# A change to a kernel

A Trainium2 kernel in raw Bass for eight cores. Each change is traced through the code before it is run; then its result is given, and at the end why.

## The inputs

From the reference program:

~~~python
kernel_name = 'mk_seq_preln_d1_jaxref_1024_6810e4'
def setup_inputs(seed: int = 0):
    np.random.seed(seed)
    _w = jnp.asarray
    def _L0_attn_setup():
        import jax, jax.numpy as jnp
        import numpy as np
        D_MODEL = 1024
        N_HEAD = 16
        HEAD_DIM = D_MODEL // N_HEAD
        LN_EPS = 1e-05
        def _split_heads(y, B, T):
            return y.reshape(B, T, N_HEAD, HEAD_DIM).transpose(1, 0, 2, 3)
        def _layernorm(y, gamma, beta):
            mu = jnp.mean(y, axis=-1, keepdims=True)
            var = jnp.mean(jnp.square(y - mu), axis=-1, keepdims=True)
            return (y - mu) * jax.lax.rsqrt(var + LN_EPS) * gamma + beta
        key = jax.random.key(seed)
        ks = jax.random.split(key, 8)
        B, T = (2, 2048)
        s = 1.0 / np.sqrt(D_MODEL)
        x = jax.random.normal(ks[0], (B, T, D_MODEL), dtype=jnp.float32)
        Wq = jax.random.uniform(ks[1], (D_MODEL, D_MODEL), jnp.float32, -s, s)
        Wk = jax.random.uniform(ks[2], (D_MODEL, D_MODEL), jnp.float32, -s, s)
        Wv = jax.random.uniform(ks[3], (D_MODEL, D_MODEL), jnp.float32, -s, s)
        Wg = jax.random.uniform(ks[4], (D_MODEL, D_MODEL), jnp.float32, -s, s)
        Wo = jax.random.uniform(ks[5], (D_MODEL, D_MODEL), jnp.float32, -s, s)
        gamma = jnp.ones((D_MODEL,), jnp.float32)
        beta = jnp.zeros((D_MODEL,), jnp.float32)
        return {'x': x, 'Wq': Wq, 'Wk': Wk, 'Wv': Wv, 'Wg': Wg, 'Wo': Wo, 'gamma': gamma, 'beta': beta}
    _L0_attn_in = _L0_attn_setup()
    def _L0_ffn_setup():
        import jax, jax.numpy as jnp
        import numpy as np
        DIM = 1024
        HIDDEN = 3072
        SCALE = 1.0 / 127.0
        def _dequant(w_int, dtype):
            return w_int.astype(dtype) * jnp.asarray(SCALE, dtype)
        key = jax.random.key(seed)
        k_x, k_g, k_u, k_d = jax.random.split(key, 4)
        x = jax.random.normal(k_x, (4, 2048, DIM), dtype=jnp.float32)
        w_gate = jax.random.randint(k_g, (HIDDEN, DIM), -127, 128, dtype=jnp.int32)
        w_up = jax.random.randint(k_u, (HIDDEN, DIM), -127, 128, dtype=jnp.int32)
        w_down = jax.random.randint(k_d, (DIM, HIDDEN), -127, 128, dtype=jnp.int32)
        return {'x': x, 'w_gate': w_gate, 'w_up': w_up, 'w_down': w_down}
    _L0_ffn_in = _L0_ffn_setup()
    _d = {
        "L0_attn_x": _L0_attn_in["x"],
        "L0_attn_Wq": _L0_attn_in["Wq"],
        "L0_attn_Wk": _L0_attn_in["Wk"],
        "L0_attn_Wv": _L0_attn_in["Wv"],
        "L0_attn_Wg": _L0_attn_in["Wg"],
        "L0_attn_Wo": _L0_attn_in["Wo"],
        "L0_attn_gamma": _L0_attn_in["gamma"],
        "L0_attn_beta": _L0_attn_in["beta"],
        "L0_ffn_w_gate": _L0_ffn_in["w_gate"],
        "L0_ffn_w_up": _L0_ffn_in["w_up"],
        "L0_ffn_w_down": _L0_ffn_in["w_down"],
    }
    _x0 = _d["L0_attn_x"]
    _d["L0_attn_x"] = jax.random.normal(jax.random.fold_in(jax.random.key(seed), 1), (1, 16384, 1024), dtype=_x0.dtype)
    del _x0
    return _d
~~~

## The kernel

This version passes the check below.

~~~python
import numpy as np
import concourse.bass as bass
import concourse.mybir as mybir
from concourse.bass_utils import run_bass_kernel_spmd
F32 = mybir.dt.float32
BF16 = mybir.dt.bfloat16
I32 = mybir.dt.int32
AF = mybir.ActivationFunctionType
ALU = mybir.AluOpType
NCORES = 8
D = 1024
C = 64
TILE = 128
T_OWN = 2048
WU = 256
T_ALL = T_OWN + WU
HID = 3072
NHC = HID // TILE
SCL = 1.0 / 127.0
EPS = 1e-5
NW = 18
NT = [2, 4, 4, 4, 4]
TB = [0, 2, 6, 10, 14]
NG = 5
V_RING = 7
F_EARLY = 4
def group_of(w):
    return 0 if w < 2 else 1 + (w - 2) // 4
def place(w):
    return w if w < 2 else (w - 2) % 4
def projections(g):
    a, n = TB[g], NT[g]
    out = []
    for i in range(n):
        out += [("G", a + i, 0), ("G", a + i, 1)]
        if i:
            out += [("L", a + i - 1, 0), ("L", a + i - 1, 1)]
    out += [("V", a, 0), ("V", a, 1)]
    out += [("L", a + n - 1, 0), ("L", a + n - 1, 1), ("ec", g)]
    out += [("K", g, p) for p in range(8)]
    if g:
        out += [("Q", g, p) for p in range(8)]
    for i in range(1, n):
        out += [("V", a + i, 0), ("V", a + i, 1)]
    return out
def hidden_order():
    early = [(hc, t4) for t4 in range(3) for hc in range(F_EARLY)]
    late = [(hc, 3) for hc in range(F_EARLY)]
    rest = [(hc, t4) for hc in range(F_EARLY, NHC) for t4 in range(4)]
    return early, late, rest
def order():
    out = []
    tiles = ("G", "V", "K", "Q", "F")
    def take(queue, n):
        got = []
        while queue and n:
            got.append(queue.pop(0))
            n -= got[-1][0] in tiles
        while queue and queue[0][0] not in tiles and not n:
            got.append(queue.pop(0))
        return got
    for w in range(6):
        out += [("ln1", w), ("n1", w)]
    p0, p1 = projections(0), projections(1)
    g0 = [u for u in p0 if u[0] in "GL"]
    g1 = [u for u in p1 if u[0] in ("G", "L", "ec")]
    out += g0[:6] + g1[:2] + g0[6:] + g1[2:-3]
    k0 = [u for u in p0 if u[0] == "K"]
    out += [("ec", 0)] + k0[:2] + g1[-3:] + k0[2:]
    out += [("kt", 0), ("kt", 1)]
    out += [u for u in p0 if u[0] == "V"]
    rest = [u for u in p1 if u[0] == "K"] + [("kt", 2), ("kt", 3)] + [u for u in p1 if u[0] in "QV"]
    out += [("A", 0)] + take(rest, 3) + [("ln1", 6), ("n1", 6)] + take(rest, 1) + [("A", 1)]
    out += take(rest, 4) + [("ln1", 7), ("n1", 7)] + take(rest, 2) + [("wo",), ("xr", 2), ("xr", 3)]
    out += take(rest, 4) + [("ln1", 8), ("n1", 8)] + take(rest, 4) + [("ln1", 9), ("n1", 9)] + rest + [("vs", 2)]
    early, late, last = hidden_order()
    for g in range(1, NG):
        if g + 1 < NG:
            queue = projections(g + 1)
            if g + 1 == NG - 1:
                i = queue.index(("Q", NG - 1, 0))
                for n in range(8):
                    queue.insert(i + 1 + 2 * n, ("x2t", n))
                i = queue.index(("V", NW - 3, 0))
                for n in (8, 9):
                    queue.insert(i + 2 * (n - 8), ("x2t", n))
                queue[i:i] = [("wgu", hc) for hc in range(F_EARLY)]
            counts = [(2, 1, 2, 1, 2)] * 4
        else:
            queue = [("F", hc, t4, k) for hc, t4 in early for k in "gu"]
            counts = [(2, 1, 0, 1, 1), (2, 1, 0, 1, 1), (1, 1, 0, 1, 1), (1, 1, 0, 1, 1)]
        for i in range(4):
            w = TB[g] + i
            n = counts[i]
            out.append(("A", w))
            out += take(queue, n[0])
            out.append(("B", w))
            out += take(queue, n[1])
            if w + 8 < NW:
                out.append(("ln1", w + 8))
            out += take(queue, n[2])
            if w + 8 < NW:
                out.append(("n1", w + 8))
            out.append(("C", w))
            out += take(queue, n[3])
            out.append(("ln2", w))
            out += take(queue, n[4])
            out.append(("n2", w))
            if w + 2 < NW:
                out.append(("xr", w + 2))
        out += queue
    out += [("F", hc, t4, k) for hc, t4 in late for k in "gu"]
    for i, (hc, t4) in enumerate(last):
        if t4 == 0:
            out.append(("wgu", hc))
        out += [("F", hc, t4, "g"), ("F", hc, t4, "u")]
        if t4 == 2 and hc % 2 == 0 and hc // 2 - 2 < 8:
            out.append(("wd", hc // 2 - 2))
    out += [("rs", 0), ("rs", 1)]
    for ts in range(16):
        out += [("D", ts, 0), ("D", ts, 1)]
        if ts + 2 < 16:
            out.append(("rs", ts + 2))
    return out
class Own:
    def __init__(self, sem):
        self.n = {}
        self.last = (sem, 0)
    def saw(self, sem):
        self.n[sem.name] = self.n.get(sem.name, 0) + 1
        self.last = (sem, self.n[sem.name])
def build_program():
    nc = bass.Bass("TRN2", target_bir_lowering=False)
    xs = nc.dram_tensor("xs", [T_ALL, D], F32, kind="ExternalInput")
    wqT = nc.dram_tensor("wqT", [D, D], F32, kind="ExternalInput")
    wkT = nc.dram_tensor("wkT", [D, D], F32, kind="ExternalInput")
    wvT = nc.dram_tensor("wvT", [D, D], F32, kind="ExternalInput")
    wgT = nc.dram_tensor("wgT", [D, D], F32, kind="ExternalInput")
    woT = nc.dram_tensor("woT", [D, D], F32, kind="ExternalInput")
    gamT = nc.dram_tensor("gamT", [TILE, 8], F32, kind="ExternalInput")
    betT = nc.dram_tensor("betT", [TILE, 8], F32, kind="ExternalInput")
    wgi = nc.dram_tensor("wgi", [D, HID], I32, kind="ExternalInput")
    wui = nc.dram_tensor("wui", [D, HID], I32, kind="ExternalInput")
    wdi = nc.dram_tensor("wdi", [HID, D], I32, kind="ExternalInput")
    out = nc.dram_tensor("out", [T_OWN, D], F32, kind="ExternalOutput")
    x2d = nc.dram_tensor("x2d", [T_OWN, D], F32)
    a2d = nc.dram_tensor("a2d", [10 * TILE, D], BF16)
    tri = np.triu(np.ones((C, C), np.float32))
    maskt = nc.inline_tensor(np.tile(tri, (2, 8)), "mask_rep")
    tri2 = np.kron(np.eye(2, dtype=np.float32), tri)
    trit = nc.inline_tensor(tri2, "tri_two")
    onest = nc.inline_tensor(np.ones((TILE, TILE), np.float32), "ones_sq")
    KB = 1024
    BASE = 16512
    def at(name, cols, dtype, kb):
        return nc.alloc_sbuf_tensor_at(name, [TILE, cols], dtype, offset=int(BASE + kb * KB))
    s_wg = at("s_wg", 8 * D, BF16, 0)
    s_wk = at("s_wk", 8 * D, BF16, 16)
    s_wq = at("s_wq", 8 * D, BF16, 32)
    s_wv = at("s_wv", 8 * D, BF16, 48)
    s_wo = at("s_wo", 8 * D, BF16, 64)
    s_xT = [at(f"s_xT{i}", 4096, BF16, 80 + 8 * i) for i in range(2)]
    s_q = [at(f"s_q{i}", 4096, BF16, 96 + 8 * i) for i in range(2)]
    s_k = [at(f"s_k{i}", 4096, BF16, 112 + 8 * i) for i in range(2)]
    s_V = [at(f"s_V{i}", D, BF16, 128 + 2 * i) for i in range(V_RING)]
    s_VS = [at(f"s_VS{i}", D, BF16, 142 + 2 * i) for i in range(2)]
    s_km = [at(f"s_km{i}", D, BF16, 146 + 2 * i) for i in range(2)]
    s_x = [at(f"s_x{i}", D, F32, 150 + 4 * i) for i in range(2)]
    s_xn = [at(f"s_xn{i}", D, BF16, 158 + 2 * i) for i in range(2)]
    s_e = at("s_e", D, F32, 162)
    s_S = [at(f"s_S{i}", D, BF16, 166 + 2 * i) for i in range(2)]
    s_P = [at(f"s_P{i}", D, BF16, 170 + 2 * i) for i in range(2)]
    s_y = [at(f"s_y{i}", D, BF16, 174 + 2 * i) for i in range(2)]
    s_sq = at("s_sq", D, BF16, 178)
    s_h = [at(f"s_h{i}", 512, BF16, 180 + i) for i in range(3)]
    s_ht = at("s_ht", 512, F32, 183)
    s_xr = [at(f"s_xr{i}", D, F32, 185 + 4 * i) for i in range(2)]
    s_a2 = [at(f"s_a2{i}", D, BF16, 193 + 2 * i) for i in range(2)]
    s_mask = at("s_mask", 512, BF16, 197)
    s_bw = at("s_bw", D, BF16, 198)
    s_ec = [at(f"s_ec{i}", 64, F32, 200 + 0.25 * i) for i in range(2)]
    s_tri = at("s_tri", TILE, BF16, 200.5)
    s_ones = at("s_ones", TILE, BF16, 200.75)
    s_eps = at("s_eps", 1, F32, 202)
    s_gam = at("s_gam", 8, F32, 201)
    s_bet = at("s_bet", 8, F32, 201.0625)
    s_st = [at(f"s_st{i}", 32, F32, 201.125 + 0.125 * i) for i in range(6)]
    s_gb = at("s_gb", D, BF16, 170)
    s_bb = at("s_bb", D, BF16, 172)
    s_x2T = at("s_x2T", 16 * D, BF16, 0)
    s_wgu = [at(f"s_wgu{i}", 2048, BF16, 32 + 4 * i) for i in range(4)]
    s_hff = [at(f"s_hff{i}", 2048, BF16, 48 + 4 * i) for i in range(NHC)]
    s_wd = at("s_wd", NHC * D, BF16, 144)
    s_x2 = [at(f"s_x2{i}", D, F32, 192 + 4 * i) for i in range(2)]
    s_act = [at(f"s_act{i}", 512, F32, 203 + 2 * i) for i in range(2)]
    p_ring = [nc.alloc_psum_tensor(f"p_r{i}", [TILE, 512], F32) for i in range(3)]
    p_b = [nc.alloc_psum_tensor(f"p_b{i}", [TILE, 512], F32) for i in range(2)]
    p_s = [nc.alloc_psum_tensor(f"p_s{i}", [TILE, 512], F32) for i in range(2)]
    p_m = nc.alloc_psum_tensor("p_m", [TILE, 512], F32)
    S = nc.alloc_semaphore
    w_in = {n: S(f"w_{n}") for n in ("wg", "wk", "wv", "wq", "wo", "c")}
    x_in = [S(f"x_in{i}") for i in range(2)]
    xt_in = [S(f"xt_in{i}") for i in range(8)]
    kt_in = [S(f"kt_in{i}") for i in range(2)]
    xr_in = [S(f"xr_in{i}") for i in range(2)]
    x2_out = [S(f"x2_out{i}") for i in range(2)]
    a2_out = [S(f"a2_out{i}") for i in range(2)]
    x2t_in = [S(f"x2t_in{i}") for i in range(4)]
    wgu_in = [S(f"wgu_in{i}") for i in range(4)]
    wd_in = S("wd_in")
    rs_in = [S(f"rs_in{i}") for i in range(2)]
    o_out = [S(f"o_out{i}") for i in range(2)]
    pe_g, pe_l, pe_v, pe_k, pe_q = S("pe_g"), S("pe_l"), S("pe_v"), S("pe_k"), S("pe_q")
    pe_wo, pe_qk, pe_st, pe_y = S("pe_wo"), S("pe_qk"), S("pe_st"), S("pe_y")
    pe_ys, pe_o, pe_f, pe_d = S("pe_ys"), S("pe_o"), S("pe_f"), S("pe_d")
    a_e, a_S, a_E, a_v, a_y, a_si = S("a_e"), S("a_S"), S("a_E"), S("a_v"), S("a_y"), S("a_si")
    a_xn, a_a2, a_m, a_ry = S("a_xn"), S("a_a2"), S("a_m"), S("a_ry")
    v_m, v_s1, v_k, v_q, v_ec = S("v_m"), S("v_s1"), S("v_k"), S("v_q"), S("v_ec")
    v_wo, v_mask, v_add, v_h = S("v_wo"), S("v_mask"), S("v_add"), S("v_h")
    v_ys, v_o, v_s2, v_hff, v_res = S("v_ys"), S("v_o"), S("v_s2"), S("v_hff"), S("v_res")
    g_vs, g_sq, g_xb = S("g_vs"), S("g_sq"), S("g_xb")
    steps = order()
    RING = {"G": 1, "L": 1, "V": 1, "K": 1, "Q": 1, "F": 1, "D": 1, "C": 2, "wo": 4}
    bank = {}
    n_ring = 0
    for st in steps:
        for i in range(RING.get(st[0], 0)):
            bank[(*st, i)] = n_ring % 3
            n_ring += 1
    f_at = {}
    for st in steps:
        if st[0] == "F" and st[3] == "g":
            f_at[st[1:3]] = len(f_at)
    def real(w):
        return w - 2
    def turned(w):
        g, wl = group_of(w), place(w)
        return xt_in[4 * (g % 2) + wl], 16 * sum(NT[o] > wl for o in range(g % 2, g + 1, 2))
    def attention_over(e):
        e.wait_ge(pe_o, 32)
        e.wait_ge(a_a2, 16)
        e.wait_ge(x2_out[0], 16 * 8)
        e.wait_ge(x2_out[1], 16 * 8)
        e.wait_ge(x2t_in[3], 16 * 4)
        e.wait_ge(x2t_in[2], 16 * 4)
    def tensor_program(t):
        busy = [None, None, None]
        def ring(key):
            b = bank[key]
            if busy[b] is not None:
                t.wait_ge(*busy[b])
            return b
        for st in steps:
            kind = st[0]
            if kind == "G":
                w, hf = st[1:]
                g, wl = group_of(w), place(w)
                if w == 0 and hf == 0:
                    t.wait_ge(w_in["wg"], 16)
                if hf == 0:
                    t.wait_ge(*turned(w))
                b = ring((*st, 0))
                for j in range(8):
                    mm = t.matmul(p_ring[b][:], s_xT[g % 2][:, 512 * j + TILE * wl:512 * j + TILE * (wl + 1)],
                                  s_wg[:, D * j + 512 * hf:D * j + 512 * (hf + 1)],
                                  start=(j == 0), stop=(j == 7))
                mm.then_inc(pe_g, 1)
                busy[b] = (a_e, 2 * w + hf + 1)
            elif kind == "L":
                w, hf = st[1:]
                if w == 0 and hf == 0:
                    t.wait_ge(w_in["c"], 16 * 5)
                t.wait_ge(a_S, w + 1)
                b = ring((*st, 0))
                for q in range(4):
                    mm = t.matmul(p_ring[b][:, TILE * q:TILE * (q + 1)],
                                  s_S[w % 2][:, 512 * hf + TILE * q:512 * hf + TILE * (q + 1)],
                                  s_tri[:], start=True, stop=True)
                mm.then_inc(pe_l, 1)
                busy[b] = (a_E, 2 * (2 * w + hf + 1))
            elif kind == "V":
                w, hf = st[1:]
                g, wl = group_of(w), place(w)
                if w == 0 and hf == 0:
                    t.wait_ge(w_in["wv"], 16)
                b = ring((*st, 0))
                for j in range(8):
                    mm = t.matmul(p_ring[b][:], s_xT[g % 2][:, 512 * j + TILE * wl:512 * j + TILE * (wl + 1)],
                                  s_wv[:, D * j + 512 * hf:D * j + 512 * (hf + 1)],
                                  start=(j == 0), stop=(j == 7))
                mm.then_inc(pe_v, 1)
                busy[b] = (a_v, 2 * w + hf + 1)
            elif kind in ("K", "Q"):
                g, p = st[1:]
                n = NT[g] * TILE
                s_w, name = (s_wk, "wk") if kind == "K" else (s_wq, "wq")
                if p == 0 and g == (0 if kind == "K" else 1):
                    t.wait_ge(w_in[name], 16)
                b = ring((*st, 0))
                for j in range(8):
                    mm = t.matmul(p_ring[b][:, 0:n], s_w[:, D * j + TILE * p:D * j + TILE * (p + 1)],
                                  s_xT[g % 2][:, 512 * j:512 * j + n],
                                  start=(j == 0), stop=(j == 7))
                if kind == "K":
                    mm.then_inc(pe_k, 1)
                    busy[b] = (v_k, 8 * g + p + 1)
                else:
                    mm.then_inc(pe_q, 1)
                    busy[b] = (v_q, 8 * (g - 1) + p + 1)
            elif kind == "wo":
                t.wait_ge(w_in["wo"], 16)
                t.wait_ge(v_wo, 2)
                for i in range(4):
                    hf = i % 2
                    lhs = s_bb if i < 2 else s_gb
                    b = ring((*st, i))
                    for j in range(8):
                        mm = t.matmul(p_ring[b][:], lhs[:, TILE * j:TILE * (j + 1)],
                                      s_wo[:, D * j + 512 * hf:D * j + 512 * (hf + 1)],
                                      start=(j == 0), stop=(j == 7))
                    mm.then_inc(pe_wo, 1)
                    busy[b] = (v_wo, 3 + hf) if i < 2 else (v_wo, 4 + 8 * (hf + 1))
            elif kind == "A":
                w = st[1]
                g, wl, r = group_of(w), place(w), w - 2
                if w >= 2:
                    t.wait_ge(v_k, 8 * (g + 1))
                    t.wait_ge(v_q, 8 * g)
                    for par in range(2):
                        if r:
                            t.wait_ge(a_y, 2 * (r - 1) + par + 1)
                        for h in range(16):
                            hp, p = h % 2, h // 2
                            rows = slice(64 * hp, 64 * (hp + 1))
                            at_c = 512 * p + TILE * wl + C * par
                            at_k = 1024 * wl + TILE * p + C * par
                            mm = t.matmul(p_b[par][rows, C * p:C * (p + 1)],
                                          s_k[g % 2][rows, at_k:at_k + C],
                                          s_q[g % 2][rows, at_c:at_c + C], start=True, stop=True)
                        mm.then_inc(pe_qk, 1)
                t.wait_ge(kt_in[w % 2], 16 * (w // 2 + 1))
                t.wait_ge(a_v, 2 * (w + 1))
                for par in range(2):
                    if w:
                        t.wait_ge(v_add, 2 * (w - 1) + par + 1)
                    rows = slice(C * par, C * (par + 1))
                    for h in range(16):
                        hp, p = h % 2, h // 2
                        mm = t.matmul(p_s[par][64 * hp:64 * (hp + 1), C * p:C * (p + 1)],
                                      s_km[w % 2][rows, 64 * h:64 * (h + 1)],
                                      s_V[w % V_RING][rows, 64 * h:64 * (h + 1)], start=True, stop=True)
                    mm.then_inc(pe_st, 1)
            elif kind == "B":
                w = st[1]
                g, wl, r = group_of(w), place(w), w - 2
                t.wait_ge(g_vs, 2 * (r + 1))
                for par in range(2):
                    t.wait_ge(v_mask, 2 * r + par + 1)
                    t.wait_ge(v_h, 2 * w + par)
                    s_hc = s_h[(2 * w + par) % 3]
                    for h in range(16):
                        hp, p = h % 2, h // 2
                        rows = slice(64 * hp, 64 * (hp + 1))
                        out_ap = p_b[par][rows, C * p:C * (p + 1)]
                        s_v = s_V[w % V_RING] if hp == par else s_VS[w % 2]
                        t.matmul(out_ap, s_v[rows, 64 * h:64 * (h + 1)],
                                 s_P[w % 2][rows, 512 * par + C * p:512 * par + C * (p + 1)],
                                 start=True, stop=False)
                        at_c = 512 * p + TILE * wl + C * par
                        mm = t.matmul(out_ap, s_hc[rows, 64 * p:64 * (p + 1)],
                                      s_q[g % 2][rows, at_c:at_c + C], start=False, stop=True)
                    mm.then_inc(pe_y, 1)
            elif kind == "C":
                w = st[1]
                r = w - 2
                t.wait_ge(a_y, 2 * (r + 1))
                if r >= 8:
                    t.wait_ge(v_ys, r - 7)
                c0 = 2 * (r % 8)
                for j in range(8):
                    t.matmul(p_m[:, c0:c0 + 1], s_y[w % 2][:, TILE * j:TILE * (j + 1)], s_ones[:, 0:1],
                             start=(j == 0), stop=(j == 7))
                t.wait_ge(g_sq, r + 1)
                for j in range(8):
                    mm = t.matmul(p_m[:, c0 + 1:c0 + 2], s_sq[:, TILE * j:TILE * (j + 1)], s_ones[:, 0:1],
                                  start=(j == 0), stop=(j == 7))
                mm.then_inc(pe_ys, 1)
                if r == 0:
                    t.wait_ge(v_wo, 20)
                for hf in range(2):
                    b = ring((*st, hf))
                    for j in range(8):
                        mm = t.matmul(p_ring[b][:], s_y[w % 2][:, TILE * j:TILE * (j + 1)],
                                      s_wo[:, D * j + 512 * hf:D * j + 512 * (hf + 1)],
                                      start=(j == 0), stop=(j == 7))
                    mm.then_inc(pe_o, 1)
                    busy[b] = (v_o, 2 * r + hf + 1)
            elif kind == "F":
                hc, t4, what = st[1:]
                i = f_at[(hc, t4)]
                if what == "g" and t4 in (0, 3):
                    t.wait_ge(wgu_in[hc % 4], 32 * (hc // 4 + 1))
                if what == "g" and hc == 0:
                    t.wait_ge(x2t_in[t4], 64)
                b = ring((*st, 0))
                at_w = 0 if what == "g" else D
                for j in range(8):
                    mm = t.matmul(p_ring[b][:], s_wgu[hc % 4][:, at_w + TILE * j:at_w + TILE * (j + 1)],
                                  s_x2T[:, 2048 * j + 512 * t4:2048 * j + 512 * (t4 + 1)],
                                  start=(j == 0), stop=(j == 7))
                mm.then_inc(pe_f, 1)
                busy[b] = (a_si, i + 1) if what == "g" else (v_hff, i + 1)
            elif kind == "D":
                ts, hf = st[1:]
                if ts == 0 and hf == 0:
                    t.wait_ge(wd_in, 16 * 8)
                    t.wait_ge(v_hff, 4 * NHC)
                b = ring((*st, 0))
                for hc in range(NHC):
                    mm = t.matmul(p_ring[b][:], s_hff[hc][:, TILE * ts:TILE * (ts + 1)],
                                  s_wd[:, D * hc + 512 * hf:D * hc + 512 * (hf + 1)],
                                  start=(hc == 0), stop=(hc == NHC - 1))
                mm.then_inc(pe_d, 1)
                busy[b] = (v_res, 2 * ts + hf + 1)
    def vector_program(v):
        own = Own(v_m)
        def moments(src, st, sem):
            for hf in range(2):
                v.bn_stats(st[:, 6 * hf:6 * hf + 6], src[:, 512 * hf:512 * (hf + 1)]).then_inc(v_m, 1)
                own.saw(v_m)
            v.wait_ge(*own.last)
            v.bn_aggr(st[:, 12:14], st[:, 0:12]).then_inc(v_m, 1)
            own.saw(v_m)
            v.wait_ge(*own.last)
            v.tensor_scalar(st[:, 15:16], st[:, 12:13], -1.0, None, ALU.mult).then_inc(sem, 1)
            own.saw(sem)
        v.memset(s_h[0][:], 0.0).then_inc(v_m, 1)
        own.saw(v_m)
        v.memset(s_eps[:], EPS).then_inc(v_m, 1)
        own.saw(v_m)
        for st in steps:
            kind = st[0]
            if kind == "ln1":
                w = st[1]
                v.wait_ge(x_in[w % 2], 16 * (w // 2 + 1))
                if w >= 2:
                    v.wait_ge(a_xn, w - 1)
                moments(s_x[w % 2], s_st[w % 2], v_s1)
            elif kind == "ec":
                g = st[1]
                n = NT[g]
                v.wait_ge(a_E, 4 * (TB[g] + n))
                v.tensor_copy(
                    s_ec[g % 2][:, 0:16 * n].rearrange("p (c q) -> p c q", q=8),
                    s_q[g % 2][:].rearrange("p (q c o) -> p c q o", q=8, o=C)[:, 0:2 * n, :, C - 1]).then_inc(v_ec, 1)
                own.saw(v_ec)
            elif kind in ("K", "Q"):
                g, p = st[1:]
                n = NT[g] * TILE
                b = bank[(*st, 0)]
                if kind == "K":
                    buf = s_k[g % 2]
                    v.wait_ge(pe_k, 8 * g + p + 1)
                    if p == 0:
                        v.wait_ge(a_E, 4 * (TB[g] + NT[g]))
                    part = buf[:].rearrange("p (w q t) -> p w q t", q=8, t=TILE)[:, 0:NT[g], p, :]
                    v.tensor_tensor(part, p_ring[b][:, 0:n].rearrange("p (w t) -> p w t", t=TILE),
                                    part, ALU.mult).then_inc(v_k, 1)
                    own.saw(v_k)
                else:
                    buf = s_q[g % 2]
                    v.wait_ge(pe_q, 8 * (g - 1) + p + 1)
                    if p == 0:
                        v.wait_ge(v_ec, g + 1)
                    v.tensor_tensor(buf[:, 512 * p:512 * p + n], p_ring[b][:, 0:n],
                                    buf[:, 512 * p:512 * p + n], ALU.mult).then_inc(v_q, 1)
                    own.saw(v_q)
            elif kind == "wo":
                v.wait_ge(w_in["c"], 16 * 5)
                for j in range(8):
                    ins = v.tensor_scalar(s_gb[:, TILE * j:TILE * (j + 1)], s_ones[:], s_gam[:, j:j + 1],
                                          1.0 / D, ALU.mult, ALU.mult)
                ins.then_inc(v_wo, 1)
                for j in range(8):
                    ins = v.tensor_scalar(s_bb[:, TILE * j:TILE * (j + 1)], s_ones[:], s_bet[:, j:j + 1],
                                          None, ALU.mult)
                ins.then_inc(v_wo, 1)
                for hf in range(2):
                    v.wait_ge(pe_wo, 1 + hf)
                    v.tensor_copy(s_bw[:, 512 * hf:512 * (hf + 1)],
                                  p_ring[bank[(*st, hf)]][:]).then_inc(v_wo, 1)
                for hf in range(2):
                    v.wait_ge(pe_wo, 3 + hf)
                    for j in range(8):
                        part = s_wo[:, D * j + 512 * hf:D * j + 512 * (hf + 1)]
                        v.scalar_tensor_tensor(part, part, s_gam[:, j:j + 1], p_ring[bank[(*st, 2 + hf)]][:],
                                               ALU.mult, ALU.subtract).then_inc(v_wo, 1)
                        own.saw(v_wo)
            elif kind == "A":
                w = st[1]
                g, wl, r = group_of(w), place(w), w - 2
                if w >= 2:
                    for par in range(2):
                        v.wait_ge(pe_qk, 2 * r + par + 1)
                        v.tensor_tensor(s_P[w % 2][:, 512 * par:512 * (par + 1)], p_b[par][:],
                                        s_mask[:], ALU.mult).then_inc(v_mask, 1)
                        own.saw(v_mask)
                for par in range(2):
                    ci = 2 * w + par
                    v.wait_ge(pe_st, ci + 1)
                    v.wait_ge(*((v_h, ci) if ci else own.last))
                    v.tensor_tensor(s_ht[:], p_s[par][:], s_h[ci % 3][:], ALU.add).then_inc(v_add, 1)
                    own.saw(v_add)
                    v.wait_ge(*own.last)
                    e0 = 8 * (2 * wl + par)
                    v.tensor_tensor(
                        s_h[(ci + 1) % 3][:].rearrange("p (q o) -> p q o", o=C),
                        s_ht[:].rearrange("p (q o) -> p q o", o=C),
                        s_ec[g % 2][:, e0:e0 + 8].unsqueeze(2).broadcast_to([TILE, 8, C]),
                        ALU.mult).then_inc(v_h, 1)
                    own.saw(v_h)
            elif kind == "C":
                w = st[1]
                r = w - 2
                sm = s_st[2 + w % 2]
                c0 = 2 * (r % 8)
                v.wait_ge(pe_ys, r + 1)
                if r >= 2:
                    v.wait_ge(v_o, 2 * (r - 1))
                v.tensor_scalar(sm[:, 0:2], p_m[:, c0:c0 + 2], 1.0 / D, None, ALU.mult).then_inc(v_m, 1)
                own.saw(v_m)
                v.wait_ge(*own.last)
                v.scalar_tensor_tensor(sm[:, 2:3], sm[:, 0:1], sm[:, 0:1], sm[:, 1:2],
                                       ALU.mult, ALU.subtract).then_inc(v_ys, 1)
                own.saw(v_ys)
                v.wait_ge(a_ry, r + 1)
                v.wait_ge(g_xb, r + 1)
                for hf in range(2):
                    v.wait_ge(pe_o, 2 * r + hf + 1)
                    half = s_xr[w % 2][:, 512 * hf:512 * (hf + 1)]
                    v.scalar_tensor_tensor(half, p_ring[bank[(*st, hf)]][:], sm[:, 4:5], half,
                                           ALU.mult, ALU.add).then_inc(v_o, 1)
                    own.saw(v_o)
            elif kind == "ln2":
                w = st[1]
                r = w - 2
                v.wait_ge(v_o, 2 * (r + 1))
                if r >= 2:
                    v.wait_ge(a_a2, r - 1)
                moments(s_xr[w % 2], s_st[4 + w % 2], v_s2)
            elif kind == "F" and st[3] == "u":
                hc, t4 = st[1:3]
                i = f_at[(hc, t4)]
                v.wait_ge(pe_f, 2 * (i + 1))
                v.wait_ge(a_si, i + 1)
                if hc == F_EARLY and t4 == 0:
                    attention_over(v)
                v.scalar_tensor_tensor(s_hff[hc][:, 512 * t4:512 * (t4 + 1)], p_ring[bank[(*st, 0)]][:],
                                       SCL * SCL, s_act[i % 2][:], ALU.mult, ALU.mult).then_inc(v_hff, 1)
                own.saw(v_hff)
            elif kind == "D":
                ts, hf = st[1:]
                v.wait_ge(pe_d, 2 * ts + hf + 1)
                v.wait_ge(rs_in[ts % 2], 16 * (ts // 2 + 1))
                half = s_x2[ts % 2][:, 512 * hf:512 * (hf + 1)]
                v.tensor_tensor(half, p_ring[bank[(*st, 0)]][:], half, ALU.add).then_inc(v_res, 1)
                own.saw(v_res)
    def scalar_program(s):
        own = Own(a_m)
        def normed(dst, src, sm, free, sem):
            s.activation(sm[:, 16:17], sm[:, 13:14], AF.Ln, bias=s_eps[:]).then_inc(a_m, 1)
            own.saw(a_m)
            s.wait_ge(*own.last)
            s.activation(sm[:, 14:15], sm[:, 16:17], AF.Exp, scale=-0.5).then_inc(a_m, 1)
            own.saw(a_m)
            s.wait_ge(*own.last)
            s.activation(sm[:, 17:18], sm[:, 15:16], AF.Copy, scale=sm[:, 14:15]).then_inc(a_m, 1)
            own.saw(a_m)
            s.wait_ge(*own.last)
            if free is not None:
                s.wait_ge(*free)
            s.activation(dst[:], src[:], AF.Identity, scale=sm[:, 14:15], bias=sm[:, 17:18]).then_inc(sem, 1)
            own.saw(sem)
        for st in steps:
            kind = st[0]
            if kind == "G":
                w, hf = st[1:]
                s.wait_ge(pe_g, 2 * w + hf + 1)
                if w and hf == 0:
                    s.wait_ge(a_S, w)
                s.activation(s_e[:, 512 * hf:512 * (hf + 1)], p_ring[bank[(*st, 0)]][:], AF.Exp,
                             scale=-1.0).then_inc(a_e, 1)
                if hf == 1:
                    s.wait_ge(a_e, 2 * (w + 1))
                    if w >= 2:
                        s.wait_ge(pe_l, 2 * (w - 1))
                    s.activation(s_S[w % 2][:], s_e[:], AF.Ln, bias=1.0).then_inc(a_S, 1)
            elif kind == "n1":
                w = st[1]
                s.wait_ge(v_s1, w + 1)
                free = None
                if w >= 2:
                    free = turned(w - 2)
                normed(s_xn[w % 2], s_x[w % 2], s_st[w % 2], free, a_xn)
            elif kind == "C":
                r = st[1] - 2
                sm = s_st[2 + r % 2]
                s.wait_ge(v_ys, r + 1)
                s.activation(sm[:, 3:4], sm[:, 2:3], AF.Ln, scale=-1.0, bias=s_eps[:]).then_inc(a_m, 1)
                own.saw(a_m)
                s.wait_ge(*own.last)
                s.activation(sm[:, 4:5], sm[:, 3:4], AF.Exp, scale=-0.5).then_inc(a_ry, 1)
                own.saw(a_ry)
            elif kind == "n2":
                w = st[1]
                r = w - 2
                s.wait_ge(v_s2, r + 1)
                if r < 2:
                    free = None
                elif r < 12:
                    free = (a2_out[w % 2], 16 * (r // 2))
                else:
                    free = (x2t_in[(r - 2) // 4], 16 * ((r - 2) % 4 + 1))
                normed(s_a2[w % 2], s_xr[w % 2], s_st[4 + w % 2], free, a_a2)
            elif kind == "L":
                w, hf = st[1:]
                g, wl = group_of(w), place(w)
                s.wait_ge(pe_l, 2 * w + hf + 1)
                if g >= 2 and wl == 0 and hf == 0:
                    if g > 2:
                        s.wait_ge(pe_y, 2 * real(TB[g - 1]))
                    else:
                        s.wait_ge(pe_st, 4)
                cum = p_ring[bank[(*st, 0)]][:]
                s.activation(
                    s_q[g % 2][:].rearrange("p (q t) -> p q t", q=8)[:, 4 * hf:4 * hf + 4, TILE * wl:TILE * (wl + 1)],
                    cum.rearrange("p (q t) -> p q t", q=4), AF.Exp, scale=-1.0).then_inc(a_E, 1)
                at_w = 1024 * wl + 512 * hf
                s.activation(s_k[g % 2][:, at_w:at_w + 512], cum, AF.Exp, scale=1.0).then_inc(a_E, 1)
            elif kind == "V":
                w, hf = st[1:]
                s.wait_ge(pe_v, 2 * w + hf + 1)
                if w >= V_RING and hf == 0:
                    s.wait_ge(pe_st, 2 * (w - V_RING + 1))
                    if w - V_RING >= 2:
                        s.wait_ge(pe_y, 2 * (real(w - V_RING) + 1))
                        s.wait_ge(g_vs, 2 * (real(w - V_RING) + 1))
                s.activation(s_V[w % V_RING][:, 512 * hf:512 * (hf + 1)], p_ring[bank[(*st, 0)]][:],
                             AF.Copy).then_inc(a_v, 1)
            elif kind == "B":
                w = st[1]
                r = w - 2
                for par in range(2):
                    s.wait_ge(pe_y, 2 * r + par + 1)
                    if r >= 2 and par == 0:
                        s.wait_ge(pe_o, 2 * (r - 1))
                        s.wait_ge(g_sq, r - 1)
                    s.activation(
                        s_y[w % 2][:].rearrange("p (q c o) -> p q c o", q=8, o=C)[:, :, par, :],
                        p_b[par][:].rearrange("p (q o) -> p q o", o=C), AF.Copy).then_inc(a_y, 1)
            elif kind == "F" and st[3] == "g":
                hc, t4 = st[1:3]
                i = f_at[(hc, t4)]
                s.wait_ge(pe_f, 2 * i + 1)
                if i >= 2:
                    s.wait_ge(v_hff, i - 1)
                s.activation(s_act[i % 2][:], p_ring[bank[(*st, 0)]][:], AF.Silu, scale=SCL).then_inc(a_si, 1)
    def sync_program(sy):
        def load_x(w):
            if w >= 2:
                sy.wait_ge(a_xn, w - 1)
            sy.dma_start(out=s_x[w % 2][:], in_=xs.ap()[TILE * w:TILE * (w + 1), :]).then_inc(x_in[w % 2], 16)
        def turn_k(w):
            g, wl = group_of(w), place(w)
            sy.wait_ge(v_k, 8 * (g + 1))
            if w >= 2:
                sy.wait_ge(pe_st, 2 * (w - 1))
            sy.dma_start(
                out=s_km[w % 2][:].rearrange("p (q c) -> p q c", c=TILE),
                in_=s_k[g % 2][:, 1024 * wl:1024 * (wl + 1)],
                transpose=True).then_inc(kt_in[w % 2], 16)
        load_x(0)
        load_x(1)
        for st in steps:
            kind = st[0]
            if kind == "n1":
                w = st[1]
                g, wl = group_of(w), place(w)
                sy.wait_ge(a_xn, w + 1)
                if g >= 2:
                    sy.wait_ge(pe_v, 2 * TB[g - 1])
                    sy.wait_ge(pe_k, 8 * (g - 1))
                sy.dma_start(
                    out=s_xT[g % 2][:].rearrange("p (j q c) -> p j q c", j=8, q=4)[:, :, wl, :],
                    in_=s_xn[w % 2][:].rearrange("p (j c) -> p j c", j=8),
                    transpose=True).then_inc(turned(w)[0], 16)
                if w + 2 < NW:
                    load_x(w + 2)
            elif kind == "kt":
                turn_k(st[1])
            elif kind == "B":
                if st[1] + 2 < NW:
                    turn_k(st[1] + 2)
            elif kind == "xr":
                w = st[1]
                r = w - 2
                if r >= 2:
                    sy.wait_ge(x2_out[w % 2], 16 * (r // 2))
                    sy.wait_ge(a_a2, r - 1)
                sy.dma_start(out=s_xr[w % 2][:], in_=xs.ap()[TILE * w:TILE * (w + 1), :]).then_inc(xr_in[w % 2], 16)
            elif kind == "ln2":
                w = st[1]
                r = w - 2
                sy.wait_ge(v_o, 2 * (r + 1))
                sy.dma_start(out=x2d.ap()[TILE * r:TILE * (r + 1), :], in_=s_xr[w % 2][:]).then_inc(x2_out[w % 2], 16)
            elif kind == "n2":
                w = st[1]
                r = w - 2
                sy.wait_ge(a_a2, r + 1)
                if r < 10:
                    sy.dma_start(out=a2d.ap()[TILE * r:TILE * (r + 1), :], in_=s_a2[w % 2][:]).then_inc(a2_out[w % 2], 16)
                else:
                    sy.wait_ge(pe_k, 8 * NG)
                    sy.dma_start(
                        out=s_x2T[:].rearrange("p (j q c) -> p j q c", j=8, q=16)[:, :, r, :],
                        in_=s_a2[w % 2][:].rearrange("p (j c) -> p j c", j=8),
                        transpose=True).then_inc(x2t_in[r // 4], 16)
            elif kind == "x2t":
                r = st[1]
                sy.wait_ge(pe_k, 8 * NG)
                sy.wait_ge(a2_out[r % 2], 16 * (r // 2 + 1))
                sy.dma_start(
                    out=s_x2T[:].rearrange("p (j q c) -> p j q c", j=8, q=16)[:, :, r, :],
                    in_=a2d.ap()[TILE * r:TILE * (r + 1), :],
                    transpose=True).then_inc(x2t_in[r // 4], 16)
            elif kind == "rs":
                ts = st[1]
                if ts == 0:
                    attention_over(sy)
                if ts >= 2:
                    sy.wait_ge(o_out[ts % 2], 16 * (ts // 2))
                sy.dma_start(out=s_x2[ts % 2][:], in_=x2d.ap()[TILE * ts:TILE * (ts + 1), :]).then_inc(rs_in[ts % 2], 16)
            elif kind == "D" and st[2] == 1:
                ts = st[1]
                sy.wait_ge(v_res, 2 * (ts + 1))
                sy.dma_start(out=out.ap()[TILE * ts:TILE * (ts + 1), :], in_=s_x2[ts % 2][:]).then_inc(o_out[ts % 2], 16)
        sy.wait_ge(o_out[0], 16 * 8)
        sy.wait_ge(o_out[1], 16 * 8)
    def gpsimd_program(g_):
        def load_w(s_w, w, sem):
            g_.dma_start(out=s_w[:].rearrange("p (i e) -> p i e", i=8),
                         in_=w.ap().rearrange("(i p) e -> p i e", p=TILE)).then_inc(sem, 16)
        load_w(s_wg, wgT, w_in["wg"])
        g_.dma_start(out=s_tri[:], in_=trit.ap()).then_inc(w_in["c"], 16)
        g_.dma_start(out=s_ones[:], in_=onest.ap()).then_inc(w_in["c"], 16)
        g_.dma_start(out=s_mask[:], in_=maskt.ap()).then_inc(w_in["c"], 16)
        g_.dma_start(out=s_gam[:], in_=gamT.ap()).then_inc(w_in["c"], 16)
        g_.dma_start(out=s_bet[:], in_=betT.ap()).then_inc(w_in["c"], 16)
        load_w(s_wk, wkT, w_in["wk"])
        load_w(s_wv, wvT, w_in["wv"])
        load_w(s_wq, wqT, w_in["wq"])
        load_w(s_wo, woT, w_in["wo"])
        own = Own(g_vs)
        def swap_v(w):
            r = w - 2
            g_.wait_ge(a_v, 2 * (w + 1))
            if r >= 2:
                g_.wait_ge(pe_y, 2 * (r - 1))
            for par in range(2):
                if own.last[1]:
                    g_.wait_ge(*own.last)
                g_.tensor_copy(s_VS[w % 2][64 * par:64 * (par + 1), :],
                               s_V[w % V_RING][64 * (1 - par):64 * (2 - par), :]).then_inc(g_vs, 1)
                own.saw(g_vs)
        for st in steps:
            kind = st[0]
            if kind == "vs":
                swap_v(st[1])
            elif kind == "A" and 2 <= st[1] < NW - 1:
                swap_v(st[1] + 1)
            elif kind == "B":
                w = st[1]
                r = w - 2
                g_.wait_ge(a_y, 2 * (r + 1))
                if r:
                    g_.wait_ge(pe_ys, r)
                g_.wait_ge(*own.last)
                g_.tensor_tensor(s_sq[:], s_y[w % 2][:], s_y[w % 2][:], ALU.mult).then_inc(g_sq, 1)
                own.saw(g_sq)
            elif kind == "xr":
                w = st[1]
                r = w - 2
                g_.wait_ge(xr_in[w % 2], 16 * (r // 2 + 1))
                if r == 0:
                    g_.wait_ge(v_wo, 4)
                if own.last[1]:
                    g_.wait_ge(*own.last)
                g_.tensor_tensor(s_xr[w % 2][:], s_xr[w % 2][:], s_bw[:], ALU.add).then_inc(g_xb, 1)
                own.saw(g_xb)
            elif kind == "wgu":
                hc = st[1]
                if hc == 0:
                    g_.wait_ge(pe_q, 8 * (NG - 1))
                elif hc >= F_EARLY:
                    last = max(f_at[(hc - 4, t4)] for t4 in range(4))
                    g_.wait_ge(pe_f, 2 * (last + 1))
                for at_w, w in ((0, wgi), (D, wui)):
                    g_.dma_start(
                        out=s_wgu[hc % 4][:, at_w:at_w + D].rearrange("p (i h) -> p i h", i=8),
                        in_=w.ap()[:, TILE * hc:TILE * (hc + 1)].rearrange(
                            "(i p) h -> p i h", p=TILE)).then_inc(wgu_in[hc % 4], 16)
            elif kind == "wd":
                i = st[1]
                if i == 0:
                    attention_over(g_)
                g_.dma_start(
                    out=s_wd[:, 3 * D * i:3 * D * (i + 1)].rearrange("p (hc d) -> p hc d", hc=3),
                    in_=wdi.ap()[3 * TILE * i:3 * TILE * (i + 1), :].rearrange(
                        "(hc p) d -> p hc d", p=TILE)).then_inc(wd_in, 16)
    with nc.Block() as block:
        @block.tensor
        def _(t):
            tensor_program(t)
        @block.vector
        def _(v):
            vector_program(v)
        @block.scalar
        def _(s):
            scalar_program(s)
        @block.sync
        def _(sy):
            sync_program(sy)
        @block.gpsimd
        def _(g_):
            gpsimd_program(g_)
    return nc
def _shard_inputs(inputs):
    x = np.asarray(inputs["L0_attn_x"], np.float32).reshape(16384, D)
    wqT = np.ascontiguousarray(np.asarray(inputs["L0_attn_Wq"], np.float32).T)
    wkT = np.ascontiguousarray(np.asarray(inputs["L0_attn_Wk"], np.float32).T)
    wvT = np.ascontiguousarray(np.asarray(inputs["L0_attn_Wv"], np.float32).T)
    wgT = np.ascontiguousarray(np.asarray(inputs["L0_attn_Wg"], np.float32).T)
    woT = np.ascontiguousarray(np.asarray(inputs["L0_attn_Wo"], np.float32).T)
    gamT = np.ascontiguousarray(
        np.asarray(inputs["L0_attn_gamma"], np.float32).reshape(8, TILE).T)
    betT = np.ascontiguousarray(
        np.asarray(inputs["L0_attn_beta"], np.float32).reshape(8, TILE).T)
    wgi = np.ascontiguousarray(np.asarray(inputs["L0_ffn_w_gate"], np.int32).T)
    wui = np.ascontiguousarray(np.asarray(inputs["L0_ffn_w_up"], np.int32).T)
    wdi = np.ascontiguousarray(np.asarray(inputs["L0_ffn_w_down"], np.int32).T)
    in_maps = []
    for c in range(NCORES):
        lo = c * T_OWN
        if c == 0:
            xsl = np.concatenate([np.zeros((WU, D), np.float32), x[0:T_OWN]], 0)
        else:
            xsl = np.ascontiguousarray(x[lo - WU:lo + T_OWN])
        in_maps.append(dict(xs=xsl, wqT=wqT, wkT=wkT, wvT=wvT, wgT=wgT, woT=woT,
                            gamT=gamT, betT=betT, wgi=wgi, wui=wui, wdi=wdi))
    return in_maps
def kernel(**inputs):
    in_maps = _shard_inputs(inputs)
    nc = build_program()
    res = run_bass_kernel_spmd(nc, in_maps, core_ids=list(range(NCORES)))
    outs = [np.asarray(res.results[c]["out"]) for c in range(NCORES)]
    full = np.concatenate(outs, axis=0).reshape(1, 16384, D)
    return full.astype(np.float32)
~~~

## The check

Each version is built for the chip and then run in the instruction-level simulator with its race detector on. The run must end, and the outputs must be finite and agree with the reference within bounds. A version can fail by a data race, a semaphore race, a deadlock, NaN or inf, wrong values, a read of memory that it has not written, or a refusal by the build. The simulator fills memory that was never written with NaN and refuses most reads of bytes that still belong to an earlier tile.

## Change 1, to the kernel above

~~~diff
--- before.py
+++ after.py
@@ -213,12 +213,12 @@
     pe_g, pe_l, pe_v, pe_k, pe_q = S("pe_g"), S("pe_l"), S("pe_v"), S("pe_k"), S("pe_q")
     pe_wo, pe_qk, pe_st, pe_y = S("pe_wo"), S("pe_qk"), S("pe_st"), S("pe_y")
     pe_ys, pe_o, pe_f, pe_d = S("pe_ys"), S("pe_o"), S("pe_f"), S("pe_d")
-    a_e, a_S, a_E, a_v, a_y, a_si = S("a_e"), S("a_S"), S("a_E"), S("a_v"), S("a_y"), S("a_si")
+    a_e, a_S, a_E, a_v, a_sq, a_si = S("a_e"), S("a_S"), S("a_E"), S("a_v"), S("a_sq"), S("a_si")
     a_xn, a_a2, a_m, a_ry = S("a_xn"), S("a_a2"), S("a_m"), S("a_ry")
     v_m, v_s1, v_k, v_q, v_ec = S("v_m"), S("v_s1"), S("v_k"), S("v_q"), S("v_ec")
-    v_wo, v_mask, v_add, v_h = S("v_wo"), S("v_mask"), S("v_add"), S("v_h")
+    v_wo, v_mask, v_add, v_h, v_y = S("v_wo"), S("v_mask"), S("v_add"), S("v_h"), S("v_y")
     v_ys, v_o, v_s2, v_hff, v_res = S("v_ys"), S("v_o"), S("v_s2"), S("v_hff"), S("v_res")
-    g_vs, g_sq, g_xb = S("g_vs"), S("g_sq"), S("g_xb")
+    g_vs, g_xb = S("g_vs"), S("g_xb")
     steps = order()
     RING = {"G": 1, "L": 1, "V": 1, "K": 1, "Q": 1, "F": 1, "D": 1, "C": 2, "wo": 4}
     bank = {}
@@ -328,7 +328,8 @@
                     t.wait_ge(v_q, 8 * g)
                     for par in range(2):
                         if r:
-                            t.wait_ge(a_y, 2 * (r - 1) + par + 1)
+                            t.wait_ge(a_sq, 2 * (r - 1) + par + 1)
+                            t.wait_ge(v_y, 2 * (r - 1) + par + 1)
                         for h in range(16):
                             hp, p = h % 2, h // 2
                             rows = slice(64 * hp, 64 * (hp + 1))
@@ -373,14 +374,14 @@
             elif kind == "C":
                 w = st[1]
                 r = w - 2
-                t.wait_ge(a_y, 2 * (r + 1))
+                t.wait_ge(v_y, 2 * (r + 1))
                 if r >= 8:
                     t.wait_ge(v_ys, r - 7)
                 c0 = 2 * (r % 8)
                 for j in range(8):
                     t.matmul(p_m[:, c0:c0 + 1], s_y[w % 2][:, TILE * j:TILE * (j + 1)], s_ones[:, 0:1],
                              start=(j == 0), stop=(j == 7))
-                t.wait_ge(g_sq, r + 1)
+                t.wait_ge(a_sq, 2 * (r + 1))
                 for j in range(8):
                     mm = t.matmul(p_m[:, c0 + 1:c0 + 2], s_sq[:, TILE * j:TILE * (j + 1)], s_ones[:, 0:1],
                                   start=(j == 0), stop=(j == 7))
@@ -519,6 +520,17 @@
                         s_ec[g % 2][:, e0:e0 + 8].unsqueeze(2).broadcast_to([TILE, 8, C]),
                         ALU.mult).then_inc(v_h, 1)
                     own.saw(v_h)
+            elif kind == "B":
+                w = st[1]
+                r = w - 2
+                if r >= 2:
+                    v.wait_ge(pe_o, 2 * (r - 1))
+                for par in range(2):
+                    v.wait_ge(pe_y, 2 * r + par + 1)
+                    v.tensor_copy(
+                        s_y[w % 2][:].rearrange("p (q c o) -> p q c o", q=8, o=C)[:, :, par, :],
+                        p_b[par][:].rearrange("p (q o) -> p q o", o=C)).then_inc(v_y, 1)
+                    own.saw(v_y)
             elif kind == "C":
                 w = st[1]
                 r = w - 2
@@ -650,14 +662,13 @@
             elif kind == "B":
                 w = st[1]
                 r = w - 2
+                if r:
+                    s.wait_ge(pe_ys, r)
                 for par in range(2):
                     s.wait_ge(pe_y, 2 * r + par + 1)
-                    if r >= 2 and par == 0:
-                        s.wait_ge(pe_o, 2 * (r - 1))
-                        s.wait_ge(g_sq, r - 1)
                     s.activation(
-                        s_y[w % 2][:].rearrange("p (q c o) -> p q c o", q=8, o=C)[:, :, par, :],
-                        p_b[par][:].rearrange("p (q o) -> p q o", o=C), AF.Copy).then_inc(a_y, 1)
+                        s_sq[:].rearrange("p (q c o) -> p q c o", q=8, o=C)[:, :, par, :],
+                        p_b[par][:].rearrange("p (q o) -> p q o", o=C), AF.Square).then_inc(a_sq, 1)
             elif kind == "F" and st[3] == "g":
                 hc, t4 = st[1:3]
                 i = f_at[(hc, t4)]
@@ -778,15 +789,6 @@
                 swap_v(st[1])
             elif kind == "A" and 2 <= st[1] < NW - 1:
                 swap_v(st[1] + 1)
-            elif kind == "B":
-                w = st[1]
-                r = w - 2
-                g_.wait_ge(a_y, 2 * (r + 1))
-                if r:
-                    g_.wait_ge(pe_ys, r)
-                g_.wait_ge(*own.last)
-                g_.tensor_tensor(s_sq[:], s_y[w % 2][:], s_y[w % 2][:], ALU.mult).then_inc(g_sq, 1)
-                own.saw(g_sq)
             elif kind == "xr":
                 w = st[1]
                 r = w - 2
~~~

### Trace

1. The diff, hunk by hunk.
 - Semaphores: `a_y` and `g_sq` go; `a_sq` (ScalarE) and `v_y` (VectorE) come.
 - Tensor "A": the guard on `p_b[par]` becomes two waits, `a_sq` and `v_y`.
 - Tensor "C": `s_y` is guarded by `v_y` and `s_sq` by `a_sq`, both at 2(r+1).
 - Vector "B" is new: `tensor_copy` of `p_b[par]` into `s_y[w % 2]`, after `pe_o` and `pe_y`.
 - Scalar "B": Square of `p_b[par]` into `s_sq`, after `pe_ys` and `pe_y`. Its waits on `pe_o` and `g_sq` go.
 - GpSimd "B" is removed, with its waits on `a_y`, `pe_ys` and `own.last`.

2. Names. Every remaining wait uses a live semaphore. `a_y` occurred in tensor A, tensor C, scalar B and GpSimd B; `g_sq` in tensor C, scalar B and GpSimd B. All are replaced or removed. Each new semaphore has one incrementing engine and is never cleared, so its counts are monotone. `own.saw(v_y)` increases once per increment and matches the hardware count.

3. Operand legality. `p_b[par]` is [128, 512] fp32 viewed as [128, 8, 64]. The destination view `[:, :, par, :]` of 1024 columns split (8, 2, 64) is also [128, 8, 64]. VectorE and ScalarE may read fp32 PSUM and write bf16 SBUF, with one PSUM input each. These operands are legal.

4. Could `s_y` be overwritten while TensorE reads it? Vector B at r waits `pe_o` ≥ 2(r-1) when r ≥ 2.
 - r=0 and r=1 are first uses of the two slots.
 - r=2 waits for 2, which covers both output halves of r=0.
 - r=9 waits for 16, covering r=7; r=15 waits for 28, covering r=13.
 The column-sum and square-sum matmuls precede those halves in TensorE order, and matmuls complete in program order. GpSimd no longer reads `s_y`. The `pe_o` wait protects the slot.

5. Could `s_sq`, a single buffer, be overwritten early? Scalar B waits `pe_ys` ≥ r for r ≥ 1. At r=1 that is the square-sum of r=0, at r=15 that of r=14. The increment sits on the last matmul reading `s_sq`. Tensor C waits `a_sq` ≥ 2(r+1), so both parities are written before the read: 2 at r=0, 32 at r=15.

6. `p_b` write after read. Tensor A at r ≥ 1 waits both `a_sq` and `v_y` at 2(r-1)+par+1. At r=1 that is 1 for par 0 and 2 for par 1; at r=15 it is 29 and 30. Both readers of the previous contents have finished before the QK matmuls write the bank again.
 The mask is earlier still: tensor B waits `v_mask` ≥ 2r+par+1 before it overwrites the scores.

7. Could the added vector wait deadlock? VectorE now stops at B(w) for `pe_y` ≥ 2r+2. TensorE reaches that through `g_vs` ≥ 2(r+1), `v_mask` and `v_h` up to 2w+1; the latter two come from vector A(w), which is earlier in VectorE order.
 At w=2, `("vs", 2)` provides the first two `g_vs` counts before A(2). For w=17, swap_v(17) runs at A(16). K and Q queue items between A and B have their VectorE consumers before B as well. Scalar B's `pe_ys` ≥ r comes from C of the preceding tile, which is earlier in every stream. No cycle forms.

8. Removed transitive waits. GpSimd swaps still wait `a_v`, `pe_y` and their own last increment. GpSimd "xr" still waits `xr_in` and, at r=0, `v_wo` ≥ 4.
 The late overlays on `s_y` and `s_sq` (the `s_wd` span 144 to 192 KiB) use `attention_over`. Its `pe_o` ≥ 32 follows TensorE's waits on `v_y` and `a_sq`, so both new writers are covered. V-ring reuse keeps `pe_st`, `pe_y` and `g_vs`.

9. Values. The square is now taken from fp32 PSUM rather than from bf16 y, and then rounded to bf16. The variance is still E[y²] minus mean², from 1024 terms. The change is on the order of bf16 rounding, with no new bias large enough to suggest failure.

10. Do the two new readers share a bank? For par 0 at r=0, ScalarE executes `s.wait_ge(pe_y, 2 * r + par + 1)` and then Square on `p_b[0][:]`. VectorE executes the same wait for 1 and then `tensor_copy` from `p_b[0][:]`. Each `p_b` tensor is [128, 512] fp32, exactly one 2 KiB bank, and both instructions cover all four quadrants.
 No `a_sq` wait exists in the vector program and no `v_y` wait in the scalar program, so nothing orders these accesses. At r=0 neither has another gate. At r=7 VectorE adds `pe_o` ≥ 12 and ScalarE `pe_ys` ≥ 7; these are old events that will usually have arrived, and one engine's completion still does not gate the other. At r=15 the situation is the same, and for par 1 both wake on the next count.

11. Does read against read matter? The Trainium skill's PSUM page says any two different engines on one bank and quadrant at the same time collide, with ScalarE-read against VectorE-read named, and that the readers mostly get wrong data. The hardware does not arbitrate.

12. Do the older accesses keep this rule? Ring banks have one evacuating engine per use and a `busy` wait before reuse. `p_s` is read only by VectorE.
 For `p_m`, vector C(r-1)'s read precedes A(r)'s mask on VectorE, and tensor B(r) waits for that mask before C(r) writes. Before the change, `p_b` passed from VectorE's mask to ScalarE's copy with TensorE between them. The pair in step 10 is the first unordered sharing of a bank.

13. Weighing. Buffer lifetimes, counts, shapes and progress all close. The remaining fault is the simultaneous ScalarE and VectorE read of `p_b[par]`, first at w=2, par 0, woken by one semaphore value. Both accesses are reads, so a detector that requires a write in each pair would let it through; that leaves considerable doubt. By the stated bank rule it is a PSUM conflict that nothing orders, and the forecast is a failure of that kind.

Verdict before the run: it fails with a data race (chance of passing: 43 in 100).

### Result

The version failed with a data race.

~~~text
PsumBankConflict: PSUM bank conflict (core 0): Activation READ(p_b0) and the earlier DVE READ(p_b0) both use PSUM bank 3, partitions 0-31, and nothing orders them: the earlier instruction is DVE instruction #117 and engine Activation is only synchronized with DVE instructions through #111.
Prior Instruction I-7441 : DVE TensorCopy out=[dt.bfloat16@s_y0_74_set:[[1024, 128], [128, 8], [1, 64]]] in=[dt.float32@p_b0_set:[[512, 128], [1, 512]]]  update:S[v_y]++1
Current Instruction I-8794 : ACT Activation out=[dt.bfloat16@s_sq_76_set:[[1024, 128], [128, 8], [1, 64]]] in=[dt.float32@p_b0_set:[[512, 128], [1, 512]], 0, 1, 0] func=ActivationFunctionType.Square  update:S[a_sq]++1
~~~

## Trying a fix

Step 10 names this pair: DVE TensorCopy I-7441 (#117, `v_y`) and ACT Square I-8794 (`a_sq`), both reading `p_b0` in bank 3. Activation is synchronized with DVE only through #111. Square must wait for the same tile and parity's copy, in both banks.

~~~diff
--- before.py
+++ after.py
@@ -667,4 +667,5 @@
                 for par in range(2):
                     s.wait_ge(pe_y, 2 * r + par + 1)
+                    s.wait_ge(v_y, 2 * r + par + 1)
                     s.activation(
                         s_sq[:].rearrange("p (q c o) -> p q c o", q=8, o=C)[:, :, par, :],
~~~

The count 2r+par+1 is exactly the copy of this tile and parity, so Square starts after it: 1 and 2 at r=0, 31 and 32 at r=15. Vector B needs only `pe_y`, an older `pe_o` and earlier steps, never the present `a_sq`, so no cycle forms. Tensor A still waits for both readers. Left over are a hidden fault from the removed GpSimd waits and the rounding of the square; both look small. Chance of passing: 90 in 100.

The patched version failed with a semaphore race.

~~~text
SemaphoreRace: Activation (I-9367) waits for semaphore $126 x2t_in2 >= 48, which can be met by SP (I-9953) (incremented it to 32), SP (I-9959) (incremented it to 48) and also by SP (I-9959) (incremented it to 48), SP (I-9964) (incremented it to 64): on hardware the wait may pass after either.
~~~

### A second try, on top of the first

The bank fault is gone, and one it hid now shows. SP adds to `x2t_in2` for r=10, 8, 9, 11: `I-9953` (r=8) to 32, `I-9959` (r=9) to 48, `I-9964` (r=11) to 64. Activation's wait, `I-9367`, is r=12's free wait for 48 in "n2". Nothing makes r=11's transpose follow r=8's, so r=9 and r=11 can supply the last 32. Removing GpSimd "B" likely exposed it: its square for w=14 followed `xr` of w=15, whose load SP issues after `I-9964`, and "C" waited for that square. SP must wait for this semaphore's earlier transposes before adding another: 48 at r=11, and 16, 32, 48 at r=13 to 15 on `x2t_in3`, where r=14 and 15 also wait for partial counts.

~~~diff
--- before.py
+++ after.py
@@ -733,4 +733,6 @@
                     sy.dma_start(out=a2d.ap()[TILE * r:TILE * (r + 1), :], in_=s_a2[w % 2][:]).then_inc(a2_out[w % 2], 16)
                 else:
+                    if r > 10 and r % 4:
+                        sy.wait_ge(x2t_in[r // 4], 16 * (r % 4))
                     sy.wait_ge(pe_k, 8 * NG)
                     sy.dma_start(
~~~

Each new wait asks for every increment already issued on its semaphore, so it is unambiguous, and r=11 or r=13 to 15 can only add after the counts Activation takes. No cycle arises: SP waits only for transposes it has issued. At r=10 the guard skips the wait, since r=8 and 9 come later, and r=12 is first on its semaphore. The risk is another order lost with GpSimd's square; the other reused counts appear gated. Chance of passing: 84 in 100.

The patched version passed the check.

The run confirms that both reported faults are gone. Ordering Square after the copy cures the bank conflict and gives up the overlap of the two reads. At r=11 the added SP wait cures the count race, and SP now holds its later work until those transposes land. The waits at r=13 to 15 answer no message and were not tested alone. The one at r=15 is more order than Activation's counts need: SP issues that transpose only after `a_a2` reaches 16, which follows Activation's last wait on `x2t_in3`. The second try's "must" is too strict in the same way, since an increment ordered after the wait is also safe. The patched version was not run on a chip.

## Why change 1 failed

The rule that decides the first fault is on the Trainium skill's PSUM page: two engines may not use one bank and quadrant at once, reads included. It lists `PSUM_COLLISION` and mostly wrong data for the readers, so a chip would risk both. Before change 1 only ScalarE read the finished output in `p_b`; GpSimd squared `s_y` from SBUF.

The second fault follows another rule. A wait for part of a semaphore's total is safe against a later increment if that increment is ordered after the wait, or after the increments that the wait counted. The transpose of r=11 was ordered after neither: SP issued it after those of r=8 and r=9 without waiting for them to land, and the increments of DMAs spread over several engines are not ordered by their issue. GpSimd's square likely carried enough order to keep this from showing before the change.

The trace in hindsight. The forecast was right. Step 10 decided it, by finding that both engines wake on the same `pe_y` count for one bank with no wait between them; step 11 supplied the rule. The result settles step 13's doubt that a "detector that requires a write in each pair would let it through": this one reports two reads. The trace named no second fault. Step 8 went through the removed waits for the buffers they guard, but not for the order they lent to the partial counts on `x2t_in`. In step 13 the claim that counts close, and the claim that the read of `p_b[par]` is the one remaining fault, were therefore false: the run with only the first repair showed the semaphore race. Its claim about progress holds, since the patched version ran to the end.

To carry over. When a change gives a PSUM bank a second reader on another engine, check that, where the two reads share a quadrant, one is ordered after the other's completion, directly or through a third engine, and not merely that both wait for the same matmul; read against read also collides. When it removes an engine's step, check also which partial semaphore counts leaned on the order that step carried.
